# Reordering of the per-step schedule on all five engines: hidden-state transposes, layer-1 products, pre-norm statistics and the xp load

A Trainium2 kernel in raw Bass, reviewed for correctness before it was run.

## The reference

~~~python
import numpy as np
import jax
import jax.numpy as jnp
def _softmax(x, axis=-1):
    return jax.nn.softmax(x, axis=axis)
def _gelu(x):
    return jax.nn.gelu(x, approximate=True)
def _silu(x):
    return jax.nn.silu(x)
def _sigmoid(x):
    return jax.nn.sigmoid(x)
def _layernorm(x, axis=-1, eps=1e-05):
    m = jnp.mean(x, axis=axis, keepdims=True)
    v = jnp.var(x, axis=axis, keepdims=True)
    return (x - m) / jnp.sqrt(v + eps)
def _scatter_add(tgt, idx, src, axis=0):
    return tgt.at[idx].add(src)
def _segment_sum(src, seg, n):
    return jax.ops.segment_sum(src, seg, n)
kernel_name = 'mk_adj_preln_d2_adj_r2_14fe14'
def setup_inputs(seed: int=0):
    np.random.seed(seed)
    _w = jnp.asarray
    def _rec_inputs():
        import jax
        import jax.numpy as jnp
        _gk = jax.random.key(seed)
        x = 7.22e-05 + 1 * jax.random.normal(jax.random.fold_in(_gk, 1), (8, 2048, 128), jnp.float32)
        _a = jax.random.bernoulli(jax.random.fold_in(_gk, 2), 0.0078125, (2048, 2048))
        _a = jnp.logical_or(_a, jnp.swapaxes(_a, -1, -2))
        _a = jnp.logical_or(_a, jnp.eye(2048, dtype=bool))
        _af = _a.astype(jnp.float32)
        _af = _af * jax.random.uniform(jax.random.fold_in(_gk, 3), (2048, 2048), jnp.float32, 0.05, 0.119748)
        adj = _af
        return (x, adj)
    x, adj = _rec_inputs()
    def _L0_gnn_setup():
        import jax, jax.numpy as jnp
        import numpy as np
        B, N, F_IN, F_OUT = (8, 2048, 128, 128)
        key = jax.random.key(seed)
        k1, k2, k3 = jax.random.split(key, 3)
        H = jax.random.normal(k1, (B, N, F_IN), dtype=jnp.float32)
        W = jax.random.normal(k2, (F_IN, F_OUT), dtype=jnp.float32) * (1.0 / np.sqrt(F_IN))
        A = jax.random.normal(k3, (N, N), dtype=jnp.float32) * (1.414 * np.sqrt(2.0 / (N + N)))
        return {'H': H, 'W': W, 'A': A}
    _L0_gnn_all = _L0_gnn_setup()
    _L0_gnn_in = {k: v for k, v in _L0_gnn_all.items() if k in ('W',)}
    del _L0_gnn_all
    def _L1_gnn_setup():
        import jax, jax.numpy as jnp
        import numpy as np
        B, J, F_IN, F_OUT = (8192, 17, 128, 128)
        key = jax.random.key(seed)
        k1, k2, k3, k4 = jax.random.split(key, 4)
        gain = 1.414
        bound = gain * np.sqrt(6.0 / (F_IN + F_OUT))
        W = jax.random.uniform(k2, (3, F_IN, F_OUT), dtype=jnp.float32, minval=-bound, maxval=bound)
        stdv = 1.0 / np.sqrt(F_OUT)
        bias = jax.random.uniform(k4, (F_OUT,), dtype=jnp.float32, minval=-stdv, maxval=stdv)
        return {'x': jax.random.normal(k1, (B, J, F_IN), dtype=jnp.float32), 'W': W, 'adj': jax.random.uniform(k3, (J, J), dtype=jnp.float32), 'bias': bias}
    _L1_gnn_all = _L1_gnn_setup()
    _L1_gnn_in = {k: v for k, v in _L1_gnn_all.items() if k in ('W', 'bias')}
    del _L1_gnn_all
    return {'x': x, 'adj': adj, 'L0_gnn_W': _L0_gnn_in['W'], 'L1_gnn_W': _L1_gnn_in['W'], 'L1_gnn_bias': _L1_gnn_in['bias']}
def reference(x, adj, L0_gnn_W, L1_gnn_W, L1_gnn_bias):
    import jax
    import jax.numpy as jnp
    def _L0_gnn_ref(H, W, A):
        import jax, jax.numpy as jnp
        import numpy as np
        B, N, F_IN, F_OUT = (8, 2048, 128, 128)
        HW = jnp.einsum('bnf,fo->bno', H, W)
        A_norm = jax.nn.relu((A + A.T) * 0.5)
        D = jnp.sum(A_norm, axis=1)
        D_safe = jnp.where(D > 0, D, 1.0)
        d_inv_sqrt = jnp.where(D > 0, D_safe ** (-0.5), 0.0)
        DAD = d_inv_sqrt[:, None] * A_norm * d_inv_sqrt[None, :]
        L_norm = jnp.eye(N, dtype=H.dtype) - DAD
        out = jnp.einsum('nm,bmo->bno', L_norm, HW)
        return jax.nn.relu(out)
    def _L1_gnn_ref(x, W, adj, bias):
        import jax, jax.numpy as jnp
        import numpy as np
        B, J, F_IN, F_OUT = (8192, 17, 128, 128)
        adj_0 = jnp.diag(jnp.diagonal(adj))
        adj_1 = jnp.triu(adj, k=1)
        adj_2 = jnp.tril(adj, k=-1)
        h = jnp.einsum('bjf,kfo->kbjo', x, W)
        out = jnp.einsum('ij,bjo->bio', adj_0, h[0]) + jnp.einsum('ij,bjo->bio', adj_1, h[1]) + jnp.einsum('ij,bjo->bio', adj_2, h[2])
        return out + bias[None, None, :]
    h = jnp.maximum(_layernorm(x, axis=-1), 0.0)
    x = x + _L0_gnn_ref(h, L0_gnn_W, adj)
    h = jnp.maximum(_layernorm(x, axis=-1), 0.0)
    x = x + _L1_gnn_ref(h, L1_gnn_W, adj, L1_gnn_bias)
    return x
_drawn_inputs = setup_inputs
def setup_inputs(seed=0):
    import zlib
    import numpy as np
    out = dict(_drawn_inputs(seed))
    spreads = {}
    factors = {}
    for name, (base, spread) in spreads.items():
        noise = np.random.default_rng([zlib.crc32(name.encode()), seed]).standard_normal(out[name].shape)
        drawn = base * np.exp(spread * noise) if base else spread * noise
        out[name] = jnp.asarray(drawn.astype(out[name].dtype))
    for name, factor in factors.items():
        out[name] = (out[name] * factor).astype(out[name].dtype)
    return out
~~~

## The kernel before

This version passed the check below.

Parts that the change does not touch are left out, as marked.

~~~python
import numpy as np
from contextlib import ExitStack
import concourse.bass as bass
from concourse import mybir
F32 = mybir.dt.float32
F32R = mybir.dt.float32r
ALU = mybir.AluOpType
ACT = mybir.ActivationFunctionType
AX = mybir.AxisListType
P = 128
B, N, F = 8, 2048, 128
NB = N // P
HB = B // 2
W = HB * F
NQ = 4
Q = N // NQ
EPS = 1e-5
L1 = 2 * NB
LAST = 4 * NB
class Step:
    def __init__(self, i, c):
        self.i, self.c = i, c
# ... lines 23 to 48 left out
def build(nc, x, adj, w_l0, w_l1, bias, out):
    s_dram = nc.dram_tensor("s_dram", (NB, P, N), F32, kind="Internal").ap()
    at_dram = nc.dram_tensor("at_dram", (NB, P, N + P), F32, kind="Internal").ap()
    t_dram = nc.dram_tensor("t_dram", (L1, P, W), F32, kind="Internal").ap()
    g_dram = nc.dram_tensor("g_dram", (L1, P, 2 * W), F32, kind="Internal").ap()
# ... lines 54 to 58 left out
    with ctx:
        def sb(name, shape, dt=F32, at=ctx):
            return at.enter_context(nc.sbuf_tensor(name, shape, dt))
        def sems(*names):
            return [ctx.enter_context(nc.semaphore(n)) for n in names]
        def many(name, n):
            return [ctx.enter_context(nc.semaphore(f"{name}{k}")) for k in range(n)]
# ... lines 66 to 84 left out
        C = sb("C", [P, NQ, Q])
        with ExitStack() as layer0:
            R = sb("R", [P, NQ, Q], at=layer0)
# ... lines 88 to 92 left out
        AT = sb("AT", [P, 2, N + P])
# ... lines 94 to 113 left out
        psAcc = ctx.enter_context(nc.psum_tensor("psAcc", [P, 2, W], F32))
        psA = ctx.enter_context(nc.psum_tensor("psA", [P, 2, 4 * P], F32))
        psZ = ctx.enter_context(nc.psum_tensor("psZ", [P, W], F32))
        psW = ctx.enter_context(nc.psum_tensor("psW", [P, W], F32))
        psG = ctx.enter_context(nc.psum_tensor("psG", [P, 2, 512], F32))
# ... lines 119 to 152 left out
        T0 = [(yTh, yTl), (hTh, hTl)]
        def blocks(ap):
            return ap.rearrange("p (b f) -> p b f", f=F)
        def strip(dram, s, back, q=None):
            a = dram[bass.ds(s.of(1, -back), 1)].rearrange("o p m -> (o p) m")
            return a if q is None else a[:, q * Q:(q + 1) * Q]
        def step_wait(eng, sem, value):
            eng.wait_ge(const0, 1)
            wait(eng, sem, value)
        block = ctx.enter_context(nc.Block())
        @block.sync
        def _(sp):
# ... lines 165 to 168 left out
            def load0(k):
                for m in stages(k):
                    if m < NB:
                        sp.dma_start(blocks(hst[:, m, :]), xv[0, m]).then_inc(ld_x0[m], 16)
                if k >= 3:
                    sp.wait_ge(p0S, FIRST0[k - 2])
# ... lines 175 to 178 left out
            def load_next(s, q):
                if s.c < NB:
                    step_wait(sp, rT, s.of(4, q - 3))
                    sp.dma_start(R[:, q, :], rows_v[bass.ds(s.of(1, 0), 1)].rearrange("o p m -> (o p) m")
                                 [:, q * Q:(q + 1) * Q]).then_inc(ld_r[q], 16)
                step_wait(sp, llo, s.of(4, q - 3))
                if 1 <= s.c <= NB:
                    step_wait(sp, st_s[q], s.of(16, 0))
                if s.c < NB:
                    src = cols_v[bass.ds(s.of(1, 0), 1), :, 4 * q:4 * q + 4, :].rearrange("o p j c -> (o p) j c")
# ... lines 189 to 205 left out
            sp.dma_start(biasb[:, :], bias.partition_broadcast(P)).then_inc(ld_bias, 16)
            sp.dma_start(blocks(xp[:, :]), xv[1, 0]).then_inc(ld_xp, 16)
            for q in range(NQ - 1):
                load_next(Step(None, 1), q)
            def body(t):
                c = t.c
                p = c % 2
                nxt = Step(t.i, c + 1)
                if c > L1:
                    store_out(t)
                if c < LAST - 1:
                    load_next(nxt, NQ - 1)
                if c < NB:
                    step_wait(sp, mk_ok, t.of(1, 1))
                    sp.dma_start(strip(at_dram, t, 0), AT[:, p, :]).then_inc(st_at[p], 16)
                for q in range(1, NQ):
                    if c < LAST - 2:
                        load_next(Step(t.i, c + 2), q - 1)
                    if q == 1 and c >= L1 + 2:
                        load_t(t)
                    if q == 2 and c < L1:
                        step_wait(sp, x1_ok, t.of(1, 0))
                        if c < NB:
                            src = xv[0, bass.ds(t.of(1, 0), 1)]
                        else:
                            src = xv[1, bass.ds(t.of(1, -NB), 1)]
                        sp.dma_start(blocks(xe[:, :]), src.rearrange("o p b f -> (o p) b f")).then_inc(ld_xe, 16)
                    if q == 2 and c < NB - 1:
                        step_wait(sp, yT, t.of(1, 1))
                        sp.dma_start(blocks(xp[:, :]), xv[1, bass.ds(t.of(1, 1), 1)]
                                     .rearrange("o p b f -> (o p) b f")).then_inc(ld_xp, 16)
                    if q == 2 and L1 <= c < LAST - 1:
                        step_wait(sp, lxl_ok, t.of(1, 1 - L1))
                        load_lx(nxt)
                        step_wait(sp, g2l_ok, t.of(1, 1 - L1))
                        load_g2(nxt)
                    if q == 3 and 2 <= c < L1 + 2:
                        step_wait(sp, tev, t.of(4, -8 + 4))
                        sp.dma_start(strip(t_dram, t, 2), x1[:, p, :]).then_inc(st_t[p], 16)
                        step_wait(sp, gev, t.of(4, -8 + 4))
                        sp.dma_start(strip(g_dram, t, 2), g12[:, :, :].rearrange("p k w -> p (k w)")).then_inc(st_g, 16)
                    if q == 3 and NB - 1 <= c < L1 + NB - 1:
                        if c == NB - 1:
                            sp.wait_ge(yT, NB)
                        else:
                            step_wait(sp, gpre_lo, t.of(1, 1 - NB))
                        if c >= L1 + 2:
                            sp.wait_ge(st_g, 16 * L1)
                        sp.dma_start(xp[:, :], strip(g_dram, t, NB - 1)[:, 0:W]).then_inc(ld_xp, 16)
                if L1 <= c < L1 + 2:
                    load_t(t)
                if c == L1 - 1:
                    load_lx(nxt)
                    load_g2(nxt)
            def load_t(t):
                p = t.c % 2
                sp.wait_ge(st_t[p], 16 * NB)
                if t.c >= L1 + 2:
                    step_wait(sp, st_o[p], t.pair(-L1, 16))
                sp.dma_start(x1[:, p, :], strip(t_dram, t, L1)).then_inc(ld_t[p], 16)
            def load_lx(s):
                back = L1 if s.c < L1 + NB else L1 + NB
                sp.dma_start(lx[:, :], strip(at_dram, s, back)[:, N:N + P]).then_inc(ld_lx, 16)
            def load_g2(s):
                step_wait(sp, st_g, s.of(16, 16 * (1 - L1)))
                sp.dma_start(g2[:, :], strip(g_dram, s, L1)[:, W:2 * W]).then_inc(ld_g2, 16)
            def store_out(t):
                step_wait(sp, o_ok, t.of(1, -L1))
                if t.c <= L1 + NB:
                    dst = ov[0, bass.ds(t.of(1, -L1 - 1), 1)]
                else:
                    dst = ov[1, bass.ds(t.of(1, -L1 - NB - 1), 1)]
                pp = (t.c - 1) % 2
                sp.dma_start(dst.rearrange("o p b f -> (o p) b f"), blocks(x1[:, pp, :])).then_inc(st_o[pp], 16)
            run_steps(sp, body)
            store_out(Step(None, LAST))
# ... lines 282 to 289 left out
        def _(pe):
# ... lines 291 to 328 left out
            for n, (k, g) in enumerate(CH0):
                if g == 0:
                    pe.wait_ge(ld_row[k % 3], 16 * (k // 3 + 1))
                    if k:
                        pe.wait_ge(ld_col[k % 3], 16 * (k // 3 + (1 if k % 3 else 0)))
                if n >= 2:
                    pe.wait_ge(p0S, n - 1)
# ... lines 336 to 352 left out
            times_W0(NB - 1)
            def turn(src, sem):
                for b in range(HB):
                    last = nc.tensor.transpose(psZ[:, b * F:(b + 1) * F], src[:, b * F:(b + 1) * F], ident[:, :])
                last.then_inc(sem, 1)
            def finish(t, k):
                c = t.c
                if k == 3 and 1 <= c <= NB:
                    if c == 1:
                        pe.wait_ge(d_ok, 1)
                    wait(pe, yThi, t.of(1, 0))
                    wait(pe, yTlo, t.of(1, 0))
                    wait(pe, prep_hi, t.of(1, NB - 1))
                    wait(pe, prep_lo, t.of(1, NB - 1))
                    by_W0(psW[:, :], yTh, yTl).then_inc(yw_ok, 1)
                if k == 7 and 2 <= c < L1 + 2:
                    wait(pe, h2_ok, t.of(1, -1))
                    if c <= NB:
                        wait(pe, yThi, t.of(1, 0))
                        wait(pe, yTlo, t.of(1, 0))
                    wait(pe, hThi, t.of(1, -2))
                    wait(pe, hTlo, t.of(1, -2))
                    turn(h2, hT)
                if k == 11 and c < NB:
                    wait(pe, p_h, t.of(1, 1))
                    if c >= 2:
                        wait(pe, hThi, t.of(1, -1))
                        wait(pe, hTlo, t.of(1, -1))
                    else:
                        wait(pe, yThi, t.of(1, 0))
                        wait(pe, yTlo, t.of(1, 0))
                    turn(xp, yT)
                if k in (11, 14) and 2 <= c < L1 + 2:
                    if k == 11:
                        wait(pe, hThi, t.of(1, -1))
                        wait(pe, hTlo, t.of(1, -1))
                    for b in ((0, 1) if k == 11 else (2, 3)):
                        f = slice(b * F, (b + 1) * F)
                        wait(pe, gev, t.of(4, -8 + b - 1))
                        mm(psG[:, b % 2, 0:3 * F], hTh[:, f], Wh[:, F:4 * F], start=True, stop=False)
                        mm(psG[:, b % 2, 0:3 * F], hTh[:, f], Wl[:, F:4 * F], start=False, stop=False)
                        mm(psG[:, b % 2, 0:3 * F], hTl[:, f], Wh[:, F:4 * F], start=False, stop=True).then_inc(g_ok, 1)
            def body(t):
                c = t.c
                rh, rl = half_of(c)
                acc = psAcc[:, c % 2, :]
                if c < 2:
                    pe.wait_ge(t0lo, NB)
                elif c < L1 + 2:
                    wait(pe, z_ok, t.of(1, -1))
                else:
                    wait(pe, o_ok, t.of(1, -1 - L1))
                if c > L1 and c != L1 + NB:
                    wait(pe, slot_hi, t.of(1, -L1))
                    wait(pe, slot_lo, t.of(1, -L1))
                for q in range(NQ):
                    wait(pe, lhi, t.of(4, q + 1))
                    wait(pe, llo, t.of(4, q + 1))
                    for j in range(4):
                        k = 4 * q + j
                        lh, ll = Lh[:, q, j * P:(j + 1) * P], Ll[:, q, j * P:(j + 1) * P]
                        if c % NB == 0:
                            pe.wait_ge(prep_hi, c + k + 1)
                            if c < L1:
                                pe.wait_ge(prep_lo, c + k + 1)
# ... lines 418 to 420 left out
                        mm(acc, lh, rl[:, k, :], start=False, stop=False)
                        mm(acc, ll, rh[:, k, :], start=False, stop=c < L1 and k == NB - 1).then_inc(used, 1)
                        finish(t, k)
                    if c < NB - 1:
# ... lines 425 to 435 left out
        def _(act):
            A = nc.scalar.activation
            act.wait_ge(ld_w, 32)
            A(Wh[:, :], x1[:, 0, :], ACT.Copy).then_inc(whi_ok, 1)
            act.wait_ge(const0, 3)
            def h0(n):
# ... lines 442 to 447 left out
            def turned0(m):
                act.wait_ge(t0, m + 1)
                wait(act, w0_ok, m - 1)
                A(T0[m % 2][0][:, :], psAcc[:, m % 2, :], ACT.Copy).then_inc(t0hi, 1)
            def got_W0(m):
                act.wait_ge(w0_ok, m + 1)
                A(hst[:, m, :], psG[:, m % 2, :], ACT.Copy).then_inc(hw0, 1)
            def copy_T(s, q):
                wait(act, rT, s.of(4, q + 1))
                if q == 0:
                    wait(act, st_at[s.c % 2], s.pair(0, 16))
                A(AT[:, s.c % 2, q * Q:(q + 1) * Q], psA[:, q % 2, :], ACT.Copy).then_inc(at_ok, 1)
            def split_hi(s, q):
                if s.c < NB:
                    wait(act, S_ok, s.of(4, q + 1))
                else:
                    wait(act, ld_c[q], s.of(16, 16))
                if s.c:
                    wait(act, used, s.of(16, -16 + 4 * q + 4))
                A(Lh[:, q, :], C[:, q, :], ACT.Relu if s.c < L1 else ACT.Copy).then_inc(lhi, 1)
                if s.c < NB:
                    act.dma_start(strip(s_dram, s, 0, q), C[:, q, :]).then_inc(st_s[q], 16)
# ... lines 470 to 485 left out
            got_W0(NB - 2)
            copy_T(Step(None, 0), 3)
            got_W0(NB - 1)
            for q in range(1, NQ):
                split_hi(Step(None, 0), q)
            for n in range(NB):
                act.wait_ge(d_inv, n // 4 + 1)
                act.wait_ge(hw0, n + 1)
                A(Xh[:, n, :], hst[:, n, :], ACT.Copy, scale=scal[:, 0, n:n + 1]).then_inc(prep_hi, 1)
            def gev_out(t, b):
                wait(act, tev, t.of(4, -8 + b + 1))
                if b == 0:
                    wait(act, st_g, t.of(16, -32))
                A(g12[:, :, b * F:(b + 1) * F],
                  psG[:, b % 2, F:3 * F].rearrange("p (k f) -> p k f", k=2), ACT.Copy).then_inc(gev, 1)
            def body(t):
                c = t.c
                pe_ = (c - 1) % 2
                nxt = Step(t.i, c + 1)
                if c:
                    split_hi(t, NQ - 1)
                if c >= L1:
                    wait(act, ld_lx, t.of(16, 16 * (1 - L1)))
                    wait(act, acc1, t.of(1, -L1))
                    A(lxh[:, :], lx[:, :], ACT.Copy).then_inc(lxh_ok, 1)
                    wait(act, ld_g2, t.of(16, 16 * (1 - L1)))
                    wait(act, slot_hi, t.of(1, -L1))
                    A(g2h[:, :], g2[:, :], ACT.Copy).then_inc(g2h_ok, 1)
                if c < NB - 1:
                    copy_T(nxt, 0)
                if c < LAST - 1:
                    split_hi(nxt, 0)
                if 1 <= c <= L1:
                    wait(act, z_ok, t.of(1, 0))
                    if c >= 3:
                        wait(act, st_t[pe_], t.pair(-1, 16))
                    elif c == 1:
                        act.wait_ge(wlo_ok, 1)
                    A(x1[:, pe_, :], z[:, :], ACT.Relu, scale=cur_e[:, 2:3]).then_inc(r1_ok, 1)
                if 1 <= c <= NB:
                    wait(act, yw_ok, t.of(1, 0))
                    A(Yh[:, bass.ds(t.of(1, -1), 1), :], psW[:, :].rearrange("p (o w) -> p o w", o=1), ACT.Copy,
                      scale=cur_e[:, 0:1]).then_inc(prep_hi, 1)
                if c < NB:
                    wait(act, p_nm, t.of(1, 1))
                    for b in range(HB):
                        f = slice(b * F, (b + 1) * F)
                        last = A(xp[:, f], xp[:, f], ACT.Relu, bias=npn.nm[:, b:b + 1], scale=npn.rs[:, b:b + 1])
                    last.then_inc(p_h, 1)
                elif c < L1 + NB:
                    prep(t)
                if 2 <= c < L1 + 2:
                    wait(act, hT, t.of(1, -1))
                    wait(act, g_ok, t.of(4, -8))
                    A(hTh[:, :], psZ[:, :], ACT.Copy).then_inc(hThi, 1)
                if c < NB - 1:
                    copy_T(nxt, 1)
                if c < LAST - 1:
                    split_hi(nxt, 1)
                if c < NB - 1:
                    copy_T(nxt, 2)
                if c < NB:
                    wait(act, yT, t.of(1, 1))
                    wait(act, yw_ok, t.of(1, 0))
                    A(yTh[:, :], psZ[:, :], ACT.Copy).then_inc(yThi, 1)
                if 2 <= c < L1 + 2:
                    gev_out(t, 0)
                    gev_out(t, 1)
                if c < LAST - 1:
                    split_hi(nxt, 2)
                if 1 <= c <= L1:
                    wait(act, e_nm, t.of(1, 0))
                    wait(act, hT, t.of(1, -1))
                    for b in range(HB):
                        f = slice(b * F, (b + 1) * F)
                        last = A(h2[:, f], x1[:, pe_, f], ACT.Relu, bias=ne.nm[:, b:b + 1], scale=ne.rs[:, b:b + 1])
                    last.then_inc(h2_ok, 1)
                if 2 <= c < L1 + 2:
                    gev_out(t, 2)
                    gev_out(t, 3)
                if c >= L1:
                    slot(t)
                if c < NB - 1:
                    copy_T(nxt, 3)
            def prep(t):
                c = t.c
                dst, _ = half_of(c + NB)
                wait(act, ld_xp, t.of(16, 16))
                act.wait_ge(used, NB * (c // NB) * NB)
                wait(act, hsum, t.of(1, 1 - NB))
                off = t.of(1, -(c // NB) * NB)
                A(dst[:, bass.ds(off, 1), :], xp[:, :].rearrange("p (o w) -> p o w", o=1), ACT.Copy).then_inc(prep_hi, 1)
            def slot(t):
                dst, _ = half_of(t.c)
                back = L1 if t.c < L1 + NB else L1 + NB
                wait(act, used, t.of(17, 1 - back))
                wait(act, g2h_ok, t.of(1, 1 - L1))
                A(dst[:, bass.ds(t.of(1, -back), 1), :], g2h[:, :].bitcast(F32).rearrange("p (o w) -> p o w", o=1),
                  ACT.Copy).then_inc(slot_hi, 1)
            run_steps(act, body)
        @block.vector
        def _(dve):
            V = nc.vector
            def stats(nrm, src, st, mv, ve, seen):
                for b in range(HB):
                    last = V.bn_stats(nrm.st[:, b, :], src[:, b * F:(b + 1) * F])
                last.then_inc(st, 1)
                step_wait(dve, st, seen)
                for b in range(HB):
                    last = V.bn_aggr(nrm.mv[:, b, :], nrm.st[:, b, :])
                last.then_inc(mv, 1)
                wait(dve, mv, seen)
                V.tensor_scalar(nrm.ve[:, :], nrm.mv[:, :, 1], EPS, None, ALU.add).then_inc(ve, 1)
            def neg_mean(nrm, sem):
                V.scalar_tensor_tensor(out=nrm.nm[:, :], in0=nrm.mv[:, :, 0], scalar=-1.0, in1=nrm.rs[:, :],
                                       op0=ALU.mult, op1=ALU.mult).then_inc(sem, 1)
            def sum_T(s, q):
                wait(dve, at_ok, s.of(4, q + 1))
                wait(dve, ld_c[q], s.of(16, 16))
                V.tensor_tensor(C[:, q, :], AT[:, s.c % 2, q * Q:(q + 1) * Q], C[:, q, :], ALU.add).then_inc(S_ok, 1)
            def split_lo(s, q):
                wait(dve, lhi, s.of(4, q + 1))
                if s.c < L1:
                    V.scalar_tensor_tensor(out=Ll[:, q, :], in0=C[:, q, :], scalar=0.0, in1=Lh[:, q, :].bitcast(F32),
                                           op0=ALU.max, op1=ALU.subtract).then_inc(llo, 1)
                else:
                    V.tensor_tensor(Ll[:, q, :], C[:, q, :], Lh[:, q, :].bitcast(F32), ALU.subtract).then_inc(llo, 1)
            V.memset(psD[:, :], 0.0).then_inc(d_zero, 1)
            V.memset(drow[:, :, :], 0.0).then_inc(d_zero, 1)
            V.memset(ones[:, :], 1.0).then_inc(const0, 1)
            dve.wait_ge(whi_ok, 1)
            V.tensor_tensor(Wl[:, :], x1[:, 0, :], Wh[:, :].bitcast(F32), ALU.subtract).then_inc(wlo_ok, 1)
            dve.wait_ge(d_zero, 2)
            def mean0(n):
                dve.wait_ge(s0_rs, n + 1)
                neg_mean(n0s[n % 2], s0_nm)
            def low0(m):
                dve.wait_ge(t0hi, m + 1)
                wait(dve, w0_ok, m - 1)
                hi, lo = T0[m % 2]
                V.tensor_tensor(lo[:, :], psAcc[:, m % 2, :], hi[:, :].bitcast(F32), ALU.subtract).then_inc(t0lo, 1)
            for n, (k, g) in enumerate(CH0):
                w = min(4, k + 1 - 4 * g) * P
# ... lines 629 to 644 left out
            low0(NB - 1)
            sum_T(Step(None, 0), 0)
            dve.wait_ge(p0R, len(CH0))
            V.reduce_sum(d2[:, :], drow[:, :, :], axis=AX.X).then_inc(d_sums, 1)
# ... lines 649 to 656 left out
            for q in range(1, NQ):
                sum_T(Step(None, 0), q)
                split_lo(Step(None, 0), q - 1)
            split_lo(Step(None, 0), NQ - 1)
            for n in range(NB):
                dve.wait_ge(prep_hi, n + 1)
                V.scalar_tensor_tensor(out=Xl[:, n, :], in0=hst[:, n, :], scalar=scal[:, 0, n:n + 1],
                                       in1=Xh[:, n, :].bitcast(F32), op0=ALU.mult, op1=ALU.subtract).then_inc(prep_lo, 1)
            dve.wait_ge(d_inv, NQ)
            V.scalar_tensor_tensor(out=scal[:, 1, :], in0=scal[:, 0, :], scalar=-0.5, in1=scal[:, 0, :],
                                   op0=ALU.mult, op1=ALU.mult).then_inc(d_ok, 1)
            V.tensor_tensor(scal[:, 2, :], dsafe[:, :], scal[:, 0, :], ALU.mult).then_inc(d_sq, 1)
            dve.wait_ge(ld_diag, 16)
            dve.wait_ge(d_sq, 1)
            dve.wait_ge(d_ok, 1)
            def pick(dst, t, shift):
                back = shift + NB * ((t.c - shift) // NB)
                o = t.of(1, -back)
                return V.tensor_copy(dst[:, :].rearrange("p (k o) -> p k o", o=1), scal[:, :, bass.ds(o, 1)])
            def t_out(t, b):
                f = slice(b * F, (b + 1) * F)
                wait(dve, g_ok, t.of(4, -8 + b + 1))
                V.scalar_tensor_tensor(out=x1[:, t.c % 2, f], in0=psG[:, b % 2, 0:F], scalar=cur_g[:, 3:4],
                                       in1=x1[:, t.c % 2, f], op0=ALU.mult, op1=ALU.add).then_inc(tev, 1)
            def body(t):
                c = t.c
                pe_ = (c - 1) % 2
                nxt = Step(t.i, c + 1)
                if c < L1 + 2:
                    picks = ([(cur_g, 2)] if c >= 2 else []) + ([(cur_e, 1 if c else 0)] if c <= L1 else [])
                    for dst, shift in picks:
                        last = pick(dst, t, shift)
                    last.then_inc(cur_ok, 1)
                    wait(dve, cur_ok, t.of(1, 1))
                if 1 <= c <= L1:
                    wait(dve, hsum, t.of(1, 0))
                    wait(dve, used, t.of(16, 0))
                    V.scalar_tensor_tensor(out=z[:, :], in0=psAcc[:, pe_, :], scalar=cur_e[:, 1:2], in1=z[:, :],
                                           op0=ALU.mult, op1=ALU.add).then_inc(z_ok, 1)
                if c > L1:
                    result(t)
                if 1 <= c < NB:
                    sum_T(t, NQ - 1)
                if c < NB:
                    wait(dve, ld_xp, t.of(16, 16))
                    stats(npn, xp, p_st, p_mv, p_ve, t.of(1, 1))
                if c:
                    split_lo(t, NQ - 1)
                if c >= L1:
                    wait(dve, lxh_ok, t.of(1, 1 - L1))
                    V.tensor_tensor(lxl[:, :], lx[:, :], lxh[:, :].bitcast(F32), ALU.subtract).then_inc(lxl_ok, 1)
                    wait(dve, g2h_ok, t.of(1, 1 - L1))
                    wait(dve, slot_lo, t.of(1, -L1))
                    V.tensor_tensor(g2l[:, :], g2[:, :], g2h[:, :].bitcast(F32), ALU.subtract).then_inc(g2l_ok, 1)
                if c < NB - 1:
                    sum_T(nxt, 0)
                if c < NB:
                    wait(dve, p_rs, t.of(1, 1))
                    neg_mean(npn, p_nm)
                if c < LAST - 1:
                    split_lo(nxt, 0)
                if 1 <= c <= L1:
                    wait(dve, r1_ok, t.of(1, 0))
                    wait(dve, ld_xe, t.of(16, 0))
                    V.tensor_tensor(x1[:, pe_, :], x1[:, pe_, :], xe[:, :], ALU.add).then_inc(x1_ok, 1)
                if 1 <= c <= NB:
                    wait(dve, prep_hi, t.of(1, NB))
                    o = t.of(1, -1)
                    V.scalar_tensor_tensor(out=Yl[:, bass.ds(o, 1), :], in0=psW[:, :].rearrange("p (o w) -> p o w", o=1),
                                           scalar=cur_e[:, 0:1], in1=Yh[:, bass.ds(o, 1), :].bitcast(F32),
                                           op0=ALU.mult, op1=ALU.subtract).then_inc(prep_lo, 1)
                if 2 <= c < L1 + 2:
                    wait(dve, hThi, t.of(1, -1))
                    V.tensor_tensor(hTl[:, :], psZ[:, :], hTh[:, :].bitcast(F32), ALU.subtract).then_inc(hTlo, 1)
                if c < NB - 1:
                    sum_T(nxt, 1)
                if 1 <= c <= L1:
                    wait(dve, x1_ok, t.of(1, 0))
                    stats(ne, x1[:, pe_, :], e_st, e_mv, e_ve, t.of(1, 0))
                if c < LAST - 1:
                    split_lo(nxt, 1)
                if c < NB:
                    wait(dve, yThi, t.of(1, 1))
                    V.tensor_tensor(yTl[:, :], psZ[:, :], yTh[:, :].bitcast(F32), ALU.subtract).then_inc(yTlo, 1)
                if 2 <= c < L1 + 2:
                    wait(dve, xb_ok, t.of(1, -1))
                    t_out(t, 0)
                    t_out(t, 1)
                if c < NB - 1:
                    sum_T(nxt, 2)
                if 1 <= c <= L1:
                    wait(dve, e_rs, t.of(1, 0))
                    neg_mean(ne, e_nm)
                if 2 <= c < L1 + 2:
                    t_out(t, 2)
                    t_out(t, 3)
                    wait(dve, tev, t.of(4, -4))
                if c < LAST - 1:
                    split_lo(nxt, 2)
                if c >= L1:
                    slot(t)
            def slot(t):
                _, dst = half_of(t.c)
                back = L1 if t.c < L1 + NB else L1 + NB
                wait(dve, used, t.of(17, 1 - back))
                wait(dve, g2l_ok, t.of(1, 1 - L1))
                V.tensor_copy(dst[:, bass.ds(t.of(1, -back), 1), :],
                              g2l[:, :].bitcast(F32).rearrange("p (o w) -> p o w", o=1)).then_inc(slot_lo, 1)
            def result(t):
                pp = (t.c - 1) % 2
                wait(dve, acc1, t.of(1, -L1))
                wait(dve, ld_t[pp], t.pair(-1 - L1, 16) + 16)
                V.tensor_tensor(x1[:, pp, :], psAcc[:, pp, :], x1[:, pp, :], ALU.add).then_inc(o_ok, 1)
            run_steps(dve, body)
            result(Step(None, LAST))
        @block.gpsimd
        def _(pool):
            G = nc.gpsimd
            G.memset(mhalf[:, :], -0.5).then_inc(const0, 1)
            G.memset(half[:, :], 0.5).then_inc(const0, 1)
            G.memset(ident[:, :], 0.0).then_inc(ident_ok, 1)
            pool.wait_ge(ident_ok, 1)
            G.affine_select(out=ident[:, :], in_=ident[:, :], compare_op=ALU.not_equal, fill=1.0,
                            base=0, pattern=[[-1, P]], channel_multiplier=1).then_inc(ident_ok, 1)
            pool.wait_ge(const0, 3)
            G.memset(colacc[:, :], 0.0).then_inc(p0C, 1)
            def power(out, base, exponent):
                return G.tensor_tensor(out=out, in0=base, in1=exponent, op=ALU.pow)
            added = {}
            for n, (k, g) in enumerate(CH0):
                if BELOW0[n]:
                    w = BELOW0[n] * P
                    pool.wait_ge(p0R, n + 1)
                    pool.wait_ge(p0C, added.get(g, 1))
                    G.tensor_tensor(out=colacc[:, 4 * g * P:4 * g * P + w], in0=colacc[:, 4 * g * P:4 * g * P + w],
                                    in1=sring[:, n % 4, 0:w], op=ALU.add).then_inc(p0C, 1)
                    added[g] = ADDS0[n + 1] + 1
                if g == k // 4:
                    for m in stages(k):
                        if m < NB:
                            pool.wait_ge(s0_ve, m + 1)
                            power(n0s[m % 2].rs[:, :], n0s[m % 2].ve[:, :], mhalf[:, 0:HB]).then_inc(s0_rs, 1)
            pool.wait_ge(d_safe, 1)
            for i in range(0, NB, 4):
                power(scal[:, 0, i:i + 4], dsafe[:, i:i + 4], mhalf[:, 0:4]).then_inc(d_inv, 1)
            def masks(s):
                p = s.c % 2
                wait(pool, S_ok, s.of(4, 4))
                at = AT[:, p, :].rearrange("p (j c) -> p j c", c=P)
                if not isinstance(s.of(1, 0), int) or s.c:
                    step_wait(pool, mk_ok, s.of(1, 0))
                G.tensor_copy(dmid[:, :].rearrange("p (o c) -> p o c", o=1), at[:, bass.ds(s.of(1, 0), 1), :]).then_inc(mk_c, 1)
                wait(pool, mk_c, s.of(1, 1))
                G.tensor_tensor(out=tiny[:, :], in0=half[:, 0:1], in1=half[:, 0:1], op=ALU.add)
                G.affine_select(out=AT[:, p, N:N + P], in_=dmid[:, :], compare_op=ALU.is_gt, fill=0.0,
                                base=0, pattern=[[1, P]], channel_multiplier=-1)
                G.affine_select(out=dmid[:, :], in_=dmid[:, :], compare_op=ALU.is_gt, fill=0.0,
                                base=0, pattern=[[-1, P]], channel_multiplier=1).then_inc(mk_s, 1)
                step_wait(pool, mk_s, s.of(1, 1))
                G.tensor_copy(at[:, bass.ds(s.of(1, 0), 1), :], dmid[:, :].rearrange("p (o c) -> p o c", o=1)).then_inc(mk_ok, 1)
            pool.wait_ge(ld_bias, 16)
            def body(t):
                c = t.c
                pe_ = (c - 1) % 2
                if c < NB:
                    masks(t)
                    wait(pool, p_ve, t.of(1, 1))
                    power(npn.rs[:, :], npn.ve[:, :], mhalf[:, 0:HB]).then_inc(p_rs, 1)
                if c < L1:
                    hi, lo = half_of(c)
                    o = t.of(1, -NB * (c // NB))
                    pool.wait_ge(prep_hi, NB * (c // NB + 1))
                    pool.wait_ge(prep_lo, NB * (c // NB + 1))
                    wait(pool, r1_ok, t.of(1, 0))
                    G.tensor_tensor(out=z[:, :].rearrange("p (o w) -> p o w", o=1), in0=hi[:, bass.ds(o, 1), :].bitcast(F32),
                                    in1=lo[:, bass.ds(o, 1), :].bitcast(F32), op=ALU.add).then_inc(hsum, 1)
                if NB <= c < L1 + NB:
                    hi, lo = half_of(c + NB)
                    wait(pool, prep_hi, t.of(1, NB + 1))
                    o = t.of(1, -(c // NB) * NB)
                    G.tensor_tensor(out=lo[:, bass.ds(o, 1), :], in0=xp[:, :].rearrange("p (o w) -> p o w", o=1),
                                    in1=hi[:, bass.ds(o, 1), :].bitcast(F32), op=ALU.subtract).then_inc(gpre_lo, 1)
                if 1 <= c <= L1:
                    wait(pool, e_ve, t.of(1, 0))
                    power(ne.rs[:, :], ne.ve[:, :], mhalf[:, 0:HB]).then_inc(e_rs, 1)
                    wait(pool, h2_ok, t.of(1, 0))
                    G.tensor_tensor(out=blocks(x1[:, pe_, :]), in0=blocks(x1[:, pe_, :]),
                                    in1=biasb[:, :].unsqueeze(1).to_broadcast([P, HB, F]), op=ALU.add).then_inc(xb_ok, 1)
            for c in (0, 1, 2, 3):
                body(Step(None, c))
            with pool.Fori(0, 5) as i:
                for c in (4, 5):
                    body(Step(i, c))
            for c in (14, 15, 16, 17):
                body(Step(None, c))
            with pool.Fori(0, 6) as i:
                for c in (18, 19):
                    body(Step(i, c))
# ... lines 855 to 861 left out
_INS = ["x", "adj", "L0_gnn_W", "L1_gnn_W", "L1_gnn_bias"]
def kernel(**inputs):
# ... lines 864 to 869 left out
    for name in _INS:
        a = _np.ascontiguousarray(inputs[name])
        arrays[f"in_{name}"] = a
        args.append(nc.dram_tensor(f"in_{name}", a.shape, _mybir.dt.from_np(a.dtype), kind="ExternalInput").ap())
    args.append(nc.dram_tensor("result", (B, N, F), _mybir.dt.float32, kind="ExternalOutput").ap())
# ... lines 875 to 878 left out
~~~

## The change

The change shortens the dependent chain inside each step. The transpose of `h2` moves to the end of the step that produces it, so the layer-1 products can run at k = 5 and 8 of the next step instead of 11 and 14. Statistics for the next `xp` are computed one step ahead, with the first set done before the loop on the startup semaphores. The `xp` reload moves to the ScalarE queue behind its last reader, and the ScalarE, VectorE and SP bodies are reordered to match.

~~~diff
--- before.py
+++ after.py
@@ -229,18 +229,14 @@
                             src = xv[0, bass.ds(t.of(1, 0), 1)]
                         else:
                             src = xv[1, bass.ds(t.of(1, -NB), 1)]
                         sp.dma_start(blocks(xe[:, :]), src.rearrange("o p b f -> (o p) b f")).then_inc(ld_xe, 16)
-                    if q == 2 and c < NB - 1:
-                        step_wait(sp, yT, t.of(1, 1))
-                        sp.dma_start(blocks(xp[:, :]), xv[1, bass.ds(t.of(1, 1), 1)]
-                                     .rearrange("o p b f -> (o p) b f")).then_inc(ld_xp, 16)
                     if q == 2 and L1 <= c < LAST - 1:
                         step_wait(sp, lxl_ok, t.of(1, 1 - L1))
                         load_lx(nxt)
                         step_wait(sp, g2l_ok, t.of(1, 1 - L1))
                         load_g2(nxt)
-                    if q == 3 and 2 <= c < L1 + 2:
+                    if q == 2 and 2 <= c < L1 + 2:
                         step_wait(sp, tev, t.of(4, -8 + 4))
                         sp.dma_start(strip(t_dram, t, 2), x1[:, p, :]).then_inc(st_t[p], 16)
                         step_wait(sp, gev, t.of(4, -8 + 4))
                         sp.dma_start(strip(g_dram, t, 2), g12[:, :, :].rearrange("p k w -> p (k w)")).then_inc(st_g, 16)
@@ -364,16 +360,8 @@
                     wait(pe, yTlo, t.of(1, 0))
                     wait(pe, prep_hi, t.of(1, NB - 1))
                     wait(pe, prep_lo, t.of(1, NB - 1))
                     by_W0(psW[:, :], yTh, yTl).then_inc(yw_ok, 1)
-                if k == 7 and 2 <= c < L1 + 2:
-                    wait(pe, h2_ok, t.of(1, -1))
-                    if c <= NB:
-                        wait(pe, yThi, t.of(1, 0))
-                        wait(pe, yTlo, t.of(1, 0))
-                    wait(pe, hThi, t.of(1, -2))
-                    wait(pe, hTlo, t.of(1, -2))
-                    turn(h2, hT)
                 if k == 11 and c < NB:
                     wait(pe, p_h, t.of(1, 1))
                     if c >= 2:
                         wait(pe, hThi, t.of(1, -1))
@@ -381,13 +369,22 @@
                     else:
                         wait(pe, yThi, t.of(1, 0))
                         wait(pe, yTlo, t.of(1, 0))
                     turn(xp, yT)
-                if k in (11, 14) and 2 <= c < L1 + 2:
-                    if k == 11:
+                if k == 15 and 1 <= c <= L1:
+                    wait(pe, h2_ok, t.of(1, 0))
+                    if c < NB:
+                        wait(pe, yThi, t.of(1, 1))
+                        wait(pe, yTlo, t.of(1, 1))
+                    elif c >= 2:
                         wait(pe, hThi, t.of(1, -1))
                         wait(pe, hTlo, t.of(1, -1))
-                    for b in ((0, 1) if k == 11 else (2, 3)):
+                    turn(h2, hT)
+                if k in (5, 8) and 2 <= c < L1 + 2:
+                    if k == 5:
+                        wait(pe, hThi, t.of(1, -1))
+                        wait(pe, hTlo, t.of(1, -1))
+                    for b in ((0, 1) if k == 5 else (2, 3)):
                         f = slice(b * F, (b + 1) * F)
                         wait(pe, gev, t.of(4, -8 + b - 1))
                         mm(psG[:, b % 2, 0:3 * F], hTh[:, f], Wh[:, F:4 * F], start=True, stop=False)
                         mm(psG[:, b % 2, 0:3 * F], hTh[:, f], Wl[:, F:4 * F], start=False, stop=False)
@@ -510,8 +507,12 @@
                     A(lxh[:, :], lx[:, :], ACT.Copy).then_inc(lxh_ok, 1)
                     wait(act, ld_g2, t.of(16, 16 * (1 - L1)))
                     wait(act, slot_hi, t.of(1, -L1))
                     A(g2h[:, :], g2[:, :], ACT.Copy).then_inc(g2h_ok, 1)
+                if 2 <= c < L1 + 2:
+                    wait(act, hT, t.of(1, -1))
+                    wait(act, g_ok, t.of(4, -8))
+                    A(hTh[:, :], psZ[:, :], ACT.Copy).then_inc(hThi, 1)
                 if c < NB - 1:
                     copy_T(nxt, 0)
                 if c < LAST - 1:
                     split_hi(nxt, 0)
@@ -521,39 +522,27 @@
                         wait(act, st_t[pe_], t.pair(-1, 16))
                     elif c == 1:
                         act.wait_ge(wlo_ok, 1)
                     A(x1[:, pe_, :], z[:, :], ACT.Relu, scale=cur_e[:, 2:3]).then_inc(r1_ok, 1)
-                if 1 <= c <= NB:
-                    wait(act, yw_ok, t.of(1, 0))
-                    A(Yh[:, bass.ds(t.of(1, -1), 1), :], psW[:, :].rearrange("p (o w) -> p o w", o=1), ACT.Copy,
-                      scale=cur_e[:, 0:1]).then_inc(prep_hi, 1)
                 if c < NB:
                     wait(act, p_nm, t.of(1, 1))
                     for b in range(HB):
                         f = slice(b * F, (b + 1) * F)
                         last = A(xp[:, f], xp[:, f], ACT.Relu, bias=npn.nm[:, b:b + 1], scale=npn.rs[:, b:b + 1])
                     last.then_inc(p_h, 1)
                 elif c < L1 + NB:
                     prep(t)
-                if 2 <= c < L1 + 2:
-                    wait(act, hT, t.of(1, -1))
-                    wait(act, g_ok, t.of(4, -8))
-                    A(hTh[:, :], psZ[:, :], ACT.Copy).then_inc(hThi, 1)
+                if 1 <= c <= NB:
+                    wait(act, yw_ok, t.of(1, 0))
+                    A(Yh[:, bass.ds(t.of(1, -1), 1), :], psW[:, :].rearrange("p (o w) -> p o w", o=1), ACT.Copy,
+                      scale=cur_e[:, 0:1]).then_inc(prep_hi, 1)
                 if c < NB - 1:
                     copy_T(nxt, 1)
-                if c < LAST - 1:
-                    split_hi(nxt, 1)
-                if c < NB - 1:
-                    copy_T(nxt, 2)
-                if c < NB:
-                    wait(act, yT, t.of(1, 1))
-                    wait(act, yw_ok, t.of(1, 0))
-                    A(yTh[:, :], psZ[:, :], ACT.Copy).then_inc(yThi, 1)
                 if 2 <= c < L1 + 2:
                     gev_out(t, 0)
                     gev_out(t, 1)
                 if c < LAST - 1:
-                    split_hi(nxt, 2)
+                    split_hi(nxt, 1)
                 if 1 <= c <= L1:
                     wait(act, e_nm, t.of(1, 0))
                     wait(act, hT, t.of(1, -1))
                     for b in range(HB):
@@ -562,8 +551,19 @@
                     last.then_inc(h2_ok, 1)
                 if 2 <= c < L1 + 2:
                     gev_out(t, 2)
                     gev_out(t, 3)
+                if c < NB - 1:
+                    copy_T(nxt, 2)
+                if c < LAST - 1:
+                    split_hi(nxt, 2)
+                if c < NB:
+                    wait(act, yT, t.of(1, 1))
+                    wait(act, yw_ok, t.of(1, 0))
+                    A(yTh[:, :], psZ[:, :], ACT.Copy).then_inc(yThi, 1)
+                    if c < NB - 1:
+                        act.dma_start(blocks(xp[:, :]), xv[1, bass.ds(t.of(1, 1), 1)]
+                                      .rearrange("o p b f -> (o p) b f")).then_inc(ld_xp, 16)
                 if c >= L1:
                     slot(t)
                 if c < NB - 1:
                     copy_T(nxt, 3)
@@ -668,8 +668,10 @@
             V.tensor_tensor(scal[:, 2, :], dsafe[:, :], scal[:, 0, :], ALU.mult).then_inc(d_sq, 1)
             dve.wait_ge(ld_diag, 16)
             dve.wait_ge(d_sq, 1)
             dve.wait_ge(d_ok, 1)
+            dve.wait_ge(ld_xp, 16)
+            stats(npn, xp, s0_st, s0_mv, s0_ve, NB + 1)
             def pick(dst, t, shift):
                 back = shift + NB * ((t.c - shift) // NB)
                 o = t.of(1, -back)
                 return V.tensor_copy(dst[:, :].rearrange("p (k o) -> p k o", o=1), scal[:, :, bass.ds(o, 1)])
@@ -696,64 +698,63 @@
                 if c > L1:
                     result(t)
                 if 1 <= c < NB:
                     sum_T(t, NQ - 1)
-                if c < NB:
-                    wait(dve, ld_xp, t.of(16, 16))
-                    stats(npn, xp, p_st, p_mv, p_ve, t.of(1, 1))
                 if c:
                     split_lo(t, NQ - 1)
+                if 2 <= c < L1 + 2:
+                    wait(dve, hThi, t.of(1, -1))
+                    V.tensor_tensor(hTl[:, :], psZ[:, :], hTh[:, :].bitcast(F32), ALU.subtract).then_inc(hTlo, 1)
                 if c >= L1:
                     wait(dve, lxh_ok, t.of(1, 1 - L1))
                     V.tensor_tensor(lxl[:, :], lx[:, :], lxh[:, :].bitcast(F32), ALU.subtract).then_inc(lxl_ok, 1)
                     wait(dve, g2h_ok, t.of(1, 1 - L1))
                     wait(dve, slot_lo, t.of(1, -L1))
                     V.tensor_tensor(g2l[:, :], g2[:, :], g2h[:, :].bitcast(F32), ALU.subtract).then_inc(g2l_ok, 1)
-                if c < NB - 1:
-                    sum_T(nxt, 0)
                 if c < NB:
                     wait(dve, p_rs, t.of(1, 1))
                     neg_mean(npn, p_nm)
+                if c < NB - 1:
+                    sum_T(nxt, 0)
                 if c < LAST - 1:
                     split_lo(nxt, 0)
                 if 1 <= c <= L1:
                     wait(dve, r1_ok, t.of(1, 0))
                     wait(dve, ld_xe, t.of(16, 0))
                     V.tensor_tensor(x1[:, pe_, :], x1[:, pe_, :], xe[:, :], ALU.add).then_inc(x1_ok, 1)
+                    wait(dve, x1_ok, t.of(1, 0))
+                    stats(ne, x1[:, pe_, :], e_st, e_mv, e_ve, t.of(1, 0))
                 if 1 <= c <= NB:
                     wait(dve, prep_hi, t.of(1, NB))
                     o = t.of(1, -1)
                     V.scalar_tensor_tensor(out=Yl[:, bass.ds(o, 1), :], in0=psW[:, :].rearrange("p (o w) -> p o w", o=1),
                                            scalar=cur_e[:, 0:1], in1=Yh[:, bass.ds(o, 1), :].bitcast(F32),
                                            op0=ALU.mult, op1=ALU.subtract).then_inc(prep_lo, 1)
-                if 2 <= c < L1 + 2:
-                    wait(dve, hThi, t.of(1, -1))
-                    V.tensor_tensor(hTl[:, :], psZ[:, :], hTh[:, :].bitcast(F32), ALU.subtract).then_inc(hTlo, 1)
                 if c < NB - 1:
                     sum_T(nxt, 1)
-                if 1 <= c <= L1:
-                    wait(dve, x1_ok, t.of(1, 0))
-                    stats(ne, x1[:, pe_, :], e_st, e_mv, e_ve, t.of(1, 0))
-                if c < LAST - 1:
-                    split_lo(nxt, 1)
-                if c < NB:
-                    wait(dve, yThi, t.of(1, 1))
-                    V.tensor_tensor(yTl[:, :], psZ[:, :], yTh[:, :].bitcast(F32), ALU.subtract).then_inc(yTlo, 1)
                 if 2 <= c < L1 + 2:
                     wait(dve, xb_ok, t.of(1, -1))
                     t_out(t, 0)
                     t_out(t, 1)
-                if c < NB - 1:
-                    sum_T(nxt, 2)
                 if 1 <= c <= L1:
                     wait(dve, e_rs, t.of(1, 0))
                     neg_mean(ne, e_nm)
+                if c < LAST - 1:
+                    split_lo(nxt, 1)
                 if 2 <= c < L1 + 2:
                     t_out(t, 2)
                     t_out(t, 3)
                     wait(dve, tev, t.of(4, -4))
+                if c < NB - 1:
+                    sum_T(nxt, 2)
                 if c < LAST - 1:
                     split_lo(nxt, 2)
+                if c < NB:
+                    wait(dve, yThi, t.of(1, 1))
+                    V.tensor_tensor(yTl[:, :], psZ[:, :], yTh[:, :].bitcast(F32), ALU.subtract).then_inc(yTlo, 1)
+                if c < NB - 1:
+                    wait(dve, ld_xp, t.of(16, 32))
+                    stats(npn, xp, p_st, p_mv, p_ve, t.of(1, 1))
                 if c >= L1:
                     slot(t)
             def slot(t):
                 _, dst = half_of(t.c)
@@ -818,11 +819,14 @@
             def body(t):
                 c = t.c
                 pe_ = (c - 1) % 2
                 if c < NB:
+                    if c:
+                        wait(pool, p_ve, t.of(1, 0))
+                    else:
+                        pool.wait_ge(s0_ve, NB + 1)
+                    power(npn.rs[:, :], npn.ve[:, :], mhalf[:, 0:HB]).then_inc(p_rs, 1)
                     masks(t)
-                    wait(pool, p_ve, t.of(1, 1))
-                    power(npn.rs[:, :], npn.ve[:, :], mhalf[:, 0:HB]).then_inc(p_rs, 1)
                 if c < L1:
                     hi, lo = half_of(c)
                     o = t.of(1, -NB * (c // NB))
                     pool.wait_ge(prep_hi, NB * (c // NB + 1))
~~~

## The check

The check is the build for the chip, then a run in the instruction-level simulator with its race detector on. The run must end, and the outputs must be finite and agree with the reference within bounds. The ways it can end:

A. it passes
B. a data race: two accesses to the same memory (SBUF, PSUM or DRAM) that nothing orders, a PSUM bank conflict among them
C. a semaphore race: a wait that different increments can meet, or an increment or clear that is not ordered with a wait and can change what the wait sees
D. deadlock or hang: instructions wait on each other for ever, whether the build finds the cycle, the simulator stops, or the run times out
E. NaN or inf turns up in an output or on the way
F. wrong values: finite, but they differ from the reference by more than the check allows
G. a read of memory that was never written or still holds another tile's data, or an access out of bounds
H. the build refuses the kernel: no space, an operand or instruction that the hardware rules do not allow, or a check of the builder such as low-precision accumulation
I. the chip stops the program with an error

## The review, before the run

Counts use NB = 16 and L1 = 32.

**`prep_hi`, `Yh`, `psW` at the step where the halves meet (least trusted).** Only ScalarE increments `prep_hi`.
- Startup brings it to 16. Each `Yh` write in steps 1..16 adds one, and each `prep(t)` in steps 16..47 adds one.
- Step 16 runs both, because `1 <= c <= NB` and `elif c < L1 + NB: prep(t)` both hold.
- The old order was `Yh` first (31 to 32), then `prep` (32 to 33). The new code puts the `Yh` block after the `p_h`/`prep` branch, so `prep(16)` raises the count to 32 and `Yh[:, 15, :]` raises it to 33.

The consumers were not renumbered. At c = 16 VectorE still does `wait(dve, prep_hi, t.of(1, NB))`, which is 32, then reads `psW` and `Yh[:, 15, :]` to form `Yl[:, 15, :]`. That wait is now met by `prep(16)`, which writes the other half's buffer (`half_of(32)`).

No other VectorE wait closes the gap:
- Its earlier waits in step 16 are `lhi` for split (17, 0), `r1_ok`, `ld_xe` and its own statistics semaphores. The ScalarE work behind them all precedes `Yh`.
- VectorE never waits on `yw_ok`. It relied on ScalarE having waited for it before `Yh`, and `prep` waits only on `ld_xp`, `used >= 256` and `hsum`.
- `split_hi(17, 0)` needs `used >= 260`. That covers the main product at k = 3 but not the `by_W0` issued after it.

So three pairs are unordered:
- the VectorE read of `Yh[:, 15, :]` against the ScalarE write;
- the VectorE read of `psW` against TensorE's write;
- the VectorE read of `psW` against ScalarE's read of the same bank. The Trainium skill's PSUM page counts two engines on one bank and quadrant as a collision, reads included.

In likely timing VectorE is still in `stats(ne, ...)` while ScalarE finishes `Yh`, so the numbers may well come out right. The ordering is still absent, and a race detector should report it.

Other consumers of `prep_hi` hold. TensorE's k = 15 product in step 16 follows the k = 8 wait on `gev`, and those `gev_out` calls come after `Yh`. The pool's `gpre_lo` waits for 33, which covers both writes.

**`psZ`.** At k = 11 with c >= 2, TensorE waits `hThi`/`hTlo >= c-1`. At k = 15 it waits `yThi`/`yTlo >= c+1` for c < 16, otherwise `hThi`/`hTlo >= c-1`. Every previous reader is covered, including c = 1 and c = 16.

**`hTh`, `hTl`, `h2`, `psG`.** `hTh` waits `g_ok >= 4c-8`, which is all products of step c-1. `h2` waits `hT >= c-1`. `psG` reuse waits on `gev` two blocks back. Safe.

**`xp` and `ld_xp`.** The ScalarE DMA follows `yT >= c+1`, so the transpose, the Relu and the statistics are done. The count is 16 before the loop, then 16(c+2), and 256 after c = 14. SP's load at c = 15 waits `yT >= 16`, which depends on that 256. No two loads are in flight on the semaphore.

**Norm buffers.** `s0_ve` reaches 17, and the pool waits `NB + 1`. Later steps wait `p_ve >= c`, with 15 increments for c = 1..15. `npn.mv`, `npn.rs` and `npn.nm` are rewritten only after the `ld_xp` chain passes through `p_h`.

**Stores.** The `t_dram`/`g_dram` stores keep their `tev`/`gev` waits. The load (c+2, 2) now behind them needs split (c+1, 2), which both engines issue after those events.

**Deadlock.** For a middle step, ScalarE, VectorE and TensorE were walked in order. `p_rs` now precedes `masks`; k = 8 needs only `gev_out` 0 and 1; k = 15 needs `h2_ok` and `yThi`; and `copy_T(nxt, 3)` follows. No cycle was found, and steps 0, 1, 15, 16, 32 and 33 also drain.

**Build and numerics.** No new operand forms appear, and the arithmetic is unchanged. ScalarE already issues DMAs with dynamic indices.

Chances: A 8, B 82, C 2, D 3, E 1, F 2, G 1, H 1, I 0.

Forecast: B

## The result

The version failed with a data race.

~~~text
PsumBankConflict: PSUM bank conflict (core 0): DVE READ(psW) and the earlier PE WRITE(psW) both use PSUM bank 5, partitions 0-31, and nothing orders them: the earlier instruction is PE instruction #1927 and engine DVE is only synchronized with PE instructions through #1915. Two engines may not access one 2048-byte PSUM bank within the same 32-partition quadrant at the same time, reads included and whether or not their bytes overlap (here partitions 0-127 on PE and 0-127 on DVE): the bank is one single-ported RAM per partition and the hardware does not arbitrate. On trn2 the NEFF runs to completion and NRT reports TRAINIUM_NC_ERROR_TYPE_PSUM_COLLISION (NRT_EXEC_COMPLETED_WITH_ERR, code 1004), a colliding read can return corrupted data and a colliding Activation or DVE write is mostly dropped; measured for every pairing of a PE write, an Activation read or write and a DVE read or write in one block, clean across quadrants and across banks. Order the two with a semaphore wait, or put them on different banks. (neuron-cc's scheduler fences such pairs, in a pass concourse does not run; Tile serializes the accesses to each PSUM bank.)
Prior Instruction I-3165 :  PE Matmult out=[dt.float32@psW_set+384:[[512, 128], [1, 128]]] in=[dt.float32r@Wh_set:[[512, 128], [1, 128]], dt.float32r@yTl_set+384:[[512, 128], [1, 128]]] start_tensor_calc=False stop_tensor_calc=True tile_size=(128, 128) tile_position=(0, 0)  update:S[yw_ok]++1
Current Instruction I-7458 : DVE TensorScalarPtr wait:S[prep_hi]>=32 out=[dt.float32r@Yl_set+7680:[[8192, 128], [1, 512]]] in=[dt.float32@psW_set:[[512, 128], [1, 512]], dt.float32@cur_e_set:[[4, 128], [1, 1]], dt.float32@Yh_set+7680:[[8192, 128], [1, 512]]] op0=AluOpType.mult reverse0=False op1=AluOpType.subtract reverse1=False apply_transpose=False is_tensor_scalar_addr=False is_scalar_tensor_tensor=True is_tensor_tensor_scan=False negate_second_output=False  update:S[prep_lo]++1
~~~

## The repair

A later version passed the same check. Against the failing version:

~~~diff
--- before.py
+++ after.py
@@ -523,24 +523,24 @@
                     elif c == 1:
                         act.wait_ge(wlo_ok, 1)
                     A(x1[:, pe_, :], z[:, :], ACT.Relu, scale=cur_e[:, 2:3]).then_inc(r1_ok, 1)
                 if c < NB:
                     wait(act, p_nm, t.of(1, 1))
                     for b in range(HB):
                         f = slice(b * F, (b + 1) * F)
                         last = A(xp[:, f], xp[:, f], ACT.Relu, bias=npn.nm[:, b:b + 1], scale=npn.rs[:, b:b + 1])
                     last.then_inc(p_h, 1)
-                elif c < L1 + NB:
-                    prep(t)
                 if 1 <= c <= NB:
                     wait(act, yw_ok, t.of(1, 0))
                     A(Yh[:, bass.ds(t.of(1, -1), 1), :], psW[:, :].rearrange("p (o w) -> p o w", o=1), ACT.Copy,
                       scale=cur_e[:, 0:1]).then_inc(prep_hi, 1)
+                if NB <= c < L1 + NB:
+                    prep(t)
                 if c < NB - 1:
                     copy_T(nxt, 1)
                 if 2 <= c < L1 + 2:
                     gev_out(t, 0)
                     gev_out(t, 1)
                 if c < LAST - 1:
                     split_hi(nxt, 1)
                 if 1 <= c <= L1:
                     wait(act, e_nm, t.of(1, 0))
~~~

## Which parts matter

Each of these was run through the same check:

- only the part of the repair at lines 532 to 533 (from `elif c < L1 + NB:`) of the failing version: deadlocked ("DeadlockException: Deadlock detected! / simulate(): machine quiescent with 12 timeline(s) still parked — deadlock: /   core 0 I-3252: parked on SemWait { wait: SyncWait { sync_type: semaphore, id: 204, ant_name: Some("h2_ok"), wait_mode: sem_ge_imm, wait_value: Some(16), wait_reg: None }, receive_overhead_ns: 12 }")
- only the part of the repair at lines 538 to 538 (from `if c < NB - 1:`) of the failing version: failed with a data race ("RaceCondition: Single-core race (core 0) / WRITE(Xh) without proper synchronization with prior op WRITE(Xh) which is Activation instruction #608, but this WRITE is only synchronized with Activation instructions through #603. / Prior Instruction I-5548 : ACT Activation wait:S[hsum]>=1 out=[dt.float32r@Xh_set:[[8192, 128], [1, 512]]] in=[dt.float32@xp_set:[[512, 128], [1, 512]], 0, 1, 0] func=ActivationFunctionType.Copy  update:S[prep_hi]++1")

## Why

The fault is one changed order on ScalarE in step c = 16. It involves a counting semaphore that two blocks of that step raise.

Only ScalarE raises `prep_hi`. The startup loop raises it 16 times. `Yh` writes under `if 1 <= c <= NB` add one in each of steps 1 to 16. `prep(t)` under `elif c < L1 + NB:` adds one in each of steps 16 to 47. Step 16 is the only step that runs both, and it begins with the count at 16 + 15 = 31.

- Before the change, `Yh[:, 15, :]` made it 32 and `prep` made it 33.
- In the failing version the `Yh` block stands after the `elif`, so `prep` makes it 32 and `Yh[:, 15, :]` makes it 33.

VectorE still waits `wait(dve, prep_hi, t.of(1, NB))`, which is 32, and then reads `psW` and `Yh[:, 15, :]`. The tool's instruction is this one: `Yl_set+7680` is 15 × 512, so `o` is 15 and c is 16, and it carries `wait:S[prep_hi]>=32`.

`prep` meets that wait, and it waits only on `ld_xp`, `used >= 256` and `hsum`. The `Yh` write is what waits for `yw_ok`, and VectorE never waits on that semaphore itself. With `Yh` on the far side of the increment, nothing carries the end of `by_W0` over to VectorE.

The PE write in the message is the `psW` matmul that updates `yw_ok`, instruction #1927. VectorE is synchronized only through #1915. By reading, the furthest PE point that VectorE has through ScalarE is `split_hi(17, 0)`, which needs `used >= 260`. That is the k = 3 product, issued just before `by_W0`. The gap of 12 would fit four blocks of three matmuls, but the body of `by_W0` is left out.

The repair deletes the `elif` with its `prep(t)` and puts `if NB <= c < L1 + NB:` with `prep(t)` after the `Yh` block. `Yh[:, 15, :]` is again the 32nd increment, and it follows `yw_ok >= 16`. VectorE's unchanged wait therefore covers both the PE write and ScalarE's own read of `psW` and write of `Yh`. This restores a real order and does not merely silence the check. The `elif` has to become a full condition because it no longer follows `if c < NB:`. In every other step at most one of the two blocks runs, so the move changes nothing there.

The two parts are halves of one move, and the runs show that neither works alone.

- **Deletion only:** `prep` is gone, and the run deadlocked with a wait on `h2_ok` for 16. By reading, the count stops at 32.
  - In Pool's step 16, the wait for `prep_hi` 33 ahead of the `gpre_lo` subtract stands before `power(ne.rs...)`. Pool parks at that wait.
  - VectorE then waits for `e_rs`, ScalarE for `e_nm`, and TensorE at k = 15 for `h2_ok`.
- **Addition only:** `prep` runs twice in a step. The second write to the same `Xh` slot has no semaphore after the first, and the run reported that `Xh` write-write race. By the code, the first `prep` would still meet 32. That run stopped on another race and does not settle it.

The rest of the change is still in the version that passed: the moved transposes, the k = 5 and 8 products, the early statistics and the ScalarE `xp` load. None of it had to be undone for the check to pass.

The message names only the PE write. The unordered pairs between ScalarE and VectorE on `Yh[:, 15, :]` and on `psW` follow from the code, and no run reported them. Nor is it shown whether the values would have been wrong.

## On a chip

Yes, if the accesses overlap in time: the Trainium skill's PSUM page and the tool message both say that two engines on one bank and quadrant raise a collision error (status 1004) and that a colliding read can return wrong data. By the code, VectorE could also use `Yh[:, 15, :]` before ScalarE has written it, giving a wrong `Yl`, and with no error where the accesses to `psW` do not overlap. No run on a chip is shown, so how often the timing would allow either is unknown.

## The review in hindsight

The review was right. The decisive step was to count `prep_hi` up to the one step where two producers run: "`prep(16)` raises the count to 32 and `Yh[:, 15, :]` raises it to 33." It then set that against the consumer's unchanged wait for 32.

It also closed the other routes. Its statement that `split_hi(17, 0)` needs `used >= 260`, which covers k = 3 "but not the `by_W0` issued after it", fits the tool's gap between #1915 and #1927. It listed the `psW` read against TensorE's write among the unordered pairs, and that is the pair the tool reported.

One small flaw: its list of VectorE's earlier waits in step 16 is incomplete. It leaves out, among others, `hsum`, `used`, `hThi` and the `lhi` wait of `split_lo(t, NQ - 1)`, and VectorE's own `cur_ok` and `x1_ok`. None of them brings in `by_W0` of step 16, so the conclusion stands.

## What to carry to other kernels

When instructions are reordered on an engine, find each counting semaphore that the moved blocks raise and any step where two different blocks raise it. If those blocks change places, the value a waiter expects stands for a different write, although every total is the same. Check too what the waiter gained indirectly: a consumer that relied on the producer's own wait can lose that order when another increment meets the count first. A move across a branch is one edit in two halves, and in the runs above each half alone failed in another way.
